# Routed-expert phase: paired tile order with shared weight slots, and scatter-add ordering split over two semaphores with a table-driven wait

A Trainium2 kernel in raw Bass, reviewed for correctness before it was run.

## The reference

~~~python
import numpy as np
import jax
import jax.numpy as jnp
def _softmax(x, axis=-1):
    return jax.nn.softmax(x, axis=axis)
def _gelu(x):
    return jax.nn.gelu(x, approximate=True)
def _silu(x):
    return jax.nn.silu(x)
def _sigmoid(x):
    return jax.nn.sigmoid(x)
def _layernorm(x, axis=-1, eps=1e-05):
    m = jnp.mean(x, axis=axis, keepdims=True)
    v = jnp.var(x, axis=axis, keepdims=True)
    return (x - m) / jnp.sqrt(v + eps)
def _scatter_add(tgt, idx, src, axis=0):
    return tgt.at[idx].add(src)
def _segment_sum(src, seg, n):
    return jax.ops.segment_sum(src, seg, n)
kernel_name = 'mk_adaln_ffn_d1_seqx_r8_98e348'
def setup_inputs(seed: int=0):
    np.random.seed(seed)
    _w = jnp.asarray
    def _rec_inputs():
        import jax
        import jax.numpy as jnp
        _rk = jax.random.key(seed)
        x = -7.109e-05 + 0.9999 * jax.random.normal(jax.random.fold_in(_rk, 1), (128, 32, 256), jnp.float32)
        _lenS = 32 - jax.random.randint(jax.random.fold_in(_rk, 7), (128,), 0, max(1, 32 // 4) + 1, jnp.int32)
        _lenS2 = 32 - jax.random.randint(jax.random.fold_in(_rk, 8), (128,), 0, max(1, 32 // 4) + 1, jnp.int32)
        itok_B_1_198 = jax.random.randint(jax.random.fold_in(_rk, 11), (128,), 1, 199, jnp.int32)
        return (x, itok_B_1_198)
    x, itok_B_1_198 = _rec_inputs()
    def _L0_cond_setup():
        import jax, jax.numpy as jnp
        import numpy as np
        B, C, T = (128, 32, 256)
        S, D = (200, 32)
        key = jax.random.key(seed)
        k1, k2, k3 = jax.random.split(key, 3)
        x = jax.random.normal(k1, (B, C, T), dtype=jnp.float32)
        conditions = jax.random.randint(k2, (B,), 0, S, dtype=jnp.int64)
        weights = jax.random.normal(k3, (S, C, D), dtype=jnp.float32) / jnp.sqrt(jnp.float32(C))
        return {'x': x, 'conditions': conditions, 'weights': weights}
    _L0_cond_all = _L0_cond_setup()
    _L0_cond_in = {k: v for k, v in _L0_cond_all.items() if k in ('weights',)}
    del _L0_cond_all
    def _L0_ffn_setup():
        import jax, jax.numpy as jnp
        import numpy as np
        H, LAT, INTER, E, G, TOPK_G, TOP_K = (256, 128, 128, 32, 4, 2, 8)
        SHARED_INTER = 512
        ROUTED_SCALE = 2.5
        B, S = (2, 128)
        def relu2(x):
            return jnp.square(jax.nn.relu(x))
        key = jax.random.key(seed)
        ks = jax.random.split(key, 9)
        w = 0.02
        return {'hidden_states': jax.random.normal(ks[0], (B, S, H), jnp.float32), 'gate_w': jax.random.normal(ks[1], (E, H), jnp.float32) * w, 'gate_bias': jax.random.normal(ks[2], (E,), jnp.float32) * w, 'fc1_w': jax.random.normal(ks[3], (LAT, H), jnp.float32) * w, 'fc2_w': jax.random.normal(ks[4], (H, LAT), jnp.float32) * w, 'w1': jax.random.normal(ks[5], (E, INTER, LAT), jnp.float32) * w, 'w2': jax.random.normal(ks[6], (E, LAT, INTER), jnp.float32) * w, 'shared_up_w': jax.random.normal(ks[7], (SHARED_INTER, H), jnp.float32) * w, 'shared_down_w': jax.random.normal(ks[8], (H, SHARED_INTER), jnp.float32) * w}
    _L0_ffn_all = _L0_ffn_setup()
    _L0_ffn_in = {k: v for k, v in _L0_ffn_all.items() if k in ('gate_w', 'gate_bias', 'fc1_w', 'fc2_w', 'w1', 'w2', 'shared_up_w', 'shared_down_w')}
    del _L0_ffn_all
    return {'x': x, 'itok_B_1_198': itok_B_1_198, 'L0_cond_weights': _L0_cond_in['weights'], 'L0_ffn_gate_w': _L0_ffn_in['gate_w'], 'L0_ffn_gate_bias': _L0_ffn_in['gate_bias'], 'L0_ffn_fc1_w': _L0_ffn_in['fc1_w'], 'L0_ffn_fc2_w': _L0_ffn_in['fc2_w'], 'L0_ffn_w1': _L0_ffn_in['w1'], 'L0_ffn_w2': _L0_ffn_in['w2'], 'L0_ffn_shared_up_w': _L0_ffn_in['shared_up_w'], 'L0_ffn_shared_down_w': _L0_ffn_in['shared_down_w']}
def reference(x, itok_B_1_198, L0_cond_weights, L0_ffn_gate_w, L0_ffn_gate_bias, L0_ffn_fc1_w, L0_ffn_fc2_w, L0_ffn_w1, L0_ffn_w2, L0_ffn_shared_up_w, L0_ffn_shared_down_w):
    import jax
    import jax.numpy as jnp
    def _L0_cond_ref(x, conditions, weights):
        import jax, jax.numpy as jnp
        import numpy as np
        B, C, T = (128, 32, 256)
        S, D = (200, 32)
        w = weights[conditions]
        return jnp.einsum('bct,bcd->bdt', x, w)
    def _L0_ffn_ref(hidden_states, gate_w, gate_bias, fc1_w, fc2_w, w1, w2, shared_up_w, shared_down_w):
        import jax, jax.numpy as jnp
        import numpy as np
        H, LAT, INTER, E, G, TOPK_G, TOP_K = (256, 128, 128, 32, 4, 2, 8)
        SHARED_INTER = 512
        ROUTED_SCALE = 2.5
        B, S = (2, 128)
        def relu2(x):
            return jnp.square(jax.nn.relu(x))
        orig_shape = hidden_states.shape
        x = hidden_states.reshape(-1, H)
        T = x.shape[0]
        logits = jnp.einsum('th,eh->te', x.astype(jnp.float32), gate_w)
        scores = jax.nn.sigmoid(logits)
        sb = scores + gate_bias
        grp = sb.reshape(T, G, E // G)
        group_scores = jax.lax.top_k(grp, 2)[0].sum(-1)
        _, gidx = jax.lax.top_k(group_scores, TOPK_G)
        gmask = jax.nn.one_hot(gidx, G, dtype=sb.dtype).sum(1)
        masked = jnp.where(gmask[:, :, None] > 0, grp, -jnp.inf).reshape(T, E)
        _, topi = jax.lax.top_k(masked, TOP_K)
        wsel = jnp.take_along_axis(scores, topi, axis=1)
        wsel = wsel / wsel.sum(-1, keepdims=True) * ROUTED_SCALE
        cw = jnp.zeros((T, E), jnp.float32).at[jnp.arange(T)[:, None], topi].add(wsel)
        x_lat = x @ fc1_w.T
        h = relu2(jnp.einsum('tl,eil->eti', x_lat, w1))
        h = h * cw.T[:, :, None]
        y_lat = jnp.einsum('eti,eli->tl', h, w2)
        routed = y_lat @ fc2_w.T
        shared = relu2(x @ shared_up_w.T) @ shared_down_w.T
        return (shared + routed).reshape(orig_shape)
    x = x + _L0_ffn_ref(_L0_cond_ref(x, itok_B_1_198, L0_cond_weights), L0_ffn_gate_w, L0_ffn_gate_bias, L0_ffn_fc1_w, L0_ffn_fc2_w, L0_ffn_w1, L0_ffn_w2, L0_ffn_shared_up_w, L0_ffn_shared_down_w)
    return x
_drawn_inputs = setup_inputs
def setup_inputs(seed=0):
    import zlib
    import numpy as np
    out = dict(_drawn_inputs(seed))
    spreads = {}
    factors = {'L0_ffn_gate_w': 8.0,
     'L0_ffn_gate_bias': 8.0,
     'L0_ffn_fc1_w': 8.0,
     'L0_ffn_fc2_w': 8.0,
     'L0_ffn_w1': 8.0,
     'L0_ffn_w2': 8.0,
     'L0_ffn_shared_up_w': 8.0,
     'L0_ffn_shared_down_w': 8.0}
    for name, (base, spread) in spreads.items():
        noise = np.random.default_rng([zlib.crc32(name.encode()), seed]).standard_normal(out[name].shape)
        drawn = base * np.exp(spread * noise) if base else spread * noise
        out[name] = jnp.asarray(drawn.astype(out[name].dtype))
    for name, factor in factors.items():
        out[name] = (out[name] * factor).astype(out[name].dtype)
    return out
~~~

## The kernel before

This version passed the check below.

Parts that the change does not touch are left out, as marked.

~~~python
from contextlib import ExitStack
import concourse.bass as bass
from concourse import mybir
B, C, H = 128, 32, 256
EXPERTS, LAT, INTER = 32, 128, 128
GROUPS, TOP_GROUPS, TOP_K = 4, 2, 8
GROUP_SIZE = EXPERTS // GROUPS
SHARED = 512
ROUTED_SCALE = 2.5
P = 128
TOKENS = B * C
BANK = 512
BT = BANK // P
BLOCKS = TOKENS // BANK
TILES = TOKENS // P
BATCH_TILE = P // C
HALVES = H // P
UNIT = 2 * BANK
SHARED_CHUNKS = SHARED // P
SHARED_UNITS = BLOCKS * 2
X_RING = 7
XC_RING = 4
SPLIT_ORDER = [1, 2, 0, 3]
ROWS_RING = 8
S_RING = 4
BATCH_BLOCKS = [2, 2, 2, 1, 1]
BATCHES = len(BATCH_BLOCKS)
FIRST_BLOCK = [sum(BATCH_BLOCKS[:n]) for n in range(BATCHES + 1)]
BATCH_OF = [k for k, n in enumerate(BATCH_BLOCKS) for _ in range(n)]
FIRST_TILE = [BT * n for n in FIRST_BLOCK]
NT = [BT * n for n in BATCH_BLOCKS]
NB = max(NT)
SCORES_RING = 4
SLOTS = TOKENS * TOP_GROUPS
BIG_TILES = SLOTS // BANK
SMALL_TILES = GROUPS - 1
X_TILES = BIG_TILES + SMALL_TILES
ROWS_OF = [BT] * BIG_TILES + [BT * (GROUPS - 1 - n) // GROUPS for n in range(SMALL_TILES)]
SIZE = [P * n for n in ROWS_OF]
PARTS = [-(-n // 2) for n in ROWS_OF]
PARTS_TO = [sum(PARTS[:n]) for n in range(X_TILES + 1)]
ADDS_TO = [sum(ROWS_OF[:n]) for n in range(X_TILES + 1)]
REGION = TOKENS + BANK
DUMMY = GROUPS * REGION
ROWS = DUMMY + BANK
ID = LAT + EXPERTS
ROW = ID + 1
PAIRS = GROUP_SIZE // 2
SHIFT = float(1 << 20)
BIG = 1e38
TAKEN = -3e38
TINY = 1e-30
INVERSE_ROOT = float(0x5f1ffff9)
STEP_LESS, STEP_ALL = 0.703952009, 1.68191391
WARM_UP = 80
DMA = 16
UP0 = 0
DOWN0 = UP0 + HALVES * SHARED
GF = LAT + EXPERTS
GF0 = DOWN0 + SHARED_CHUNKS * H
FC2_0 = GF0 + HALVES * GF
SMALL = FC2_0 + H
REST = SMALL - GF0
K0 = 0
TRI0 = K0 + GROUPS * BLOCKS
TILE0 = TRI0 + GROUPS * GROUPS
FIRST0 = TILE0 + BIG_TILES * GROUPS
REGION0 = FIRST0 + BIG_TILES
SMALL0 = REGION0 + GROUPS
INDEX0 = SMALL0 + SMALL_TILES
TABLE_CONSTS = INDEX0 + GROUPS
T_ROW, T_GROUP, T_NEED = (n * X_TILES for n in range(3))
T_PAD = 3 * X_TILES
TABLE = T_PAD + GROUPS
def adaln_ffn(nc, x, cond, cond_w, gate_b, ids, pad_rows, region, table_consts, up_w, down_w, rest_w, experts_raw, out):
    f32, f32r, i32 = mybir.dt.float32, mybir.dt.float32r, mybir.dt.int32
    ALU, ACT, AX = mybir.AluOpType, mybir.ActivationFunctionType, mybir.AxisListType
    x_rows = x.rearrange("b c h -> (b c) h").rearrange("(n p) h -> p n h", p=P)
    out_rows = out[0:TOKENS, :].rearrange("(n p) h -> p n h", p=P)
    cond_dram = nc.dram_tensor("cond_dram", (B, C, C), f32).ap()
    rows_dram = nc.dram_tensor("rows_dram", (ROWS, ROW), f32).ap()
    w_dram = nc.dram_tensor("w_dram", (GROUPS, P, PAIRS, 2, 2, 2 * P), f32).ap()
    s_dram = nc.dram_tensor("s_dram", (S_RING, EXPERTS * BANK), f32).ap()
    with ExitStack() as ctx:
        def sb(name, shape, dt=f32):
            return ctx.enter_context(nc.sbuf_tensor(name, shape, dt))
        def sem(name):
            return ctx.enter_context(nc.semaphore(name))
        def sems(name, n):
            return [sem(f"{name}{i}") for i in range(n)]
        x_in = sb("x_in", [P, X_RING, BT, H])
        cond_bd = sb("cond_bd", [P, TILES, P])
        scale_ring = cond_bd[:, :, :].rearrange("q n d -> q (n d)").rearrange("q (u t) -> q u t", u=PAIRS)
        cond_sb = sb("cond_sb", [P, 1], i32)
        xc_hi = sb("xc_hi", [P, XC_RING, HALVES, BANK], f32r)
        xc_lo = sb("xc_lo", [P, XC_RING, HALVES, BANK], f32r)
        small_hi = sb("small_hi", [P, SMALL], f32r)
        small_lo = sb("small_lo", [P, SMALL], f32r)
        w_ring = sb("w_ring", [P, 2, PAIRS, 2, 2, 2 * P], f32r)
        scaled = sb("scaled", [P, 2, UNIT])
        act_full = sb("act_full", [P, 2, UNIT])
# ... lines 102 to 127 left out
        first, count, second, group_score, rank_at, low, high = (
            sb(n, [P, NB, GROUPS])
            for n in ("first", "count", "second", "group_score", "rank_at", "low", "high"))
        group_gt, group_eq = (sb(n, [P, NB, GROUPS, GROUPS]) for n in ("group_gt", "group_eq"))
        total = sb("total", [P, NB])
# ... lines 133 to 142 left out
        t_skip = sb("t_skip", [1, GROUPS])
        t_past = sb("t_past", [1, BIG_TILES, GROUPS])
        t_jump = sb("t_jump", [1, BIG_TILES, GROUPS])
        t_rest, t_rank = (sb(n, [1, GROUPS]) for n in ("t_rest", "t_rank"))
        t_over, t_same = (sb(n, [1, GROUPS, GROUPS]) for n in ("t_over", "t_same"))
        t_spare = sb("t_spare", [1, 1])
        t_place = sb("t_place", [1, SMALL_TILES])
        t_is, t_part = (sb(n, [1, SMALL_TILES, GROUPS]) for n in ("t_is", "t_part"))
        t_group = sb("t_group", [1, X_TILES])
        t_row = sb("t_row", [1, X_TILES])
        table = sb("table", [1, TABLE], i32)
        raw_up = scaled[:, 0, :]
        raw_down = scaled[:, 1, :]
        raw_rest = act_full[:, 0, 0:REST]
        raw_experts = res[:, :, :]
        cond_rows = routing[:, :, :].rearrange("q a c -> q (a c)")
        h_banks = ctx.enter_context(nc.psum_tensor("h_banks", [P, 2, UNIT], f32))
        y_banks = ctx.enter_context(nc.psum_tensor("y_banks", [P, UNIT], f32))
        t_banks = ctx.enter_context(nc.psum_tensor("t_banks", [P, 2, BANK], f32))
        rank_ps = t_banks[:, 0, 2 * GF:2 * GF + NB * GROUPS].rearrange("q (n g) -> q n g", g=GROUPS)
        count_ps = t_banks[:, 1, 2 * GF:2 * GF + GROUPS]
        gf_tiles = t_banks[:, :, 0:2 * GF].rearrange("q a (m c) -> q a m c", c=GF)
        x_loaded = sems("x_loaded", X_RING)
        cond_idx_loaded = sem("cond_idx_loaded")
        bias_loaded = sem("bias_loaded")
# ... lines 168 to 172 left out
        cond_gathered = sem("cond_gathered")
        cond_stored = sems("cond_stored", 2)
        cond_loaded = sems("cond_loaded", 2)
        shared_stored = sems("shared_stored", X_RING)
        w_stored = [sems(f"w_stored{slot}_", 2) for slot in range(2)]
        dummy_stored = sem("dummy_stored")
        out_zeroed = sem("out_zeroed")
        pads_stored = sem("pads_stored")
        rows_scattered = sem("rows_scattered")
        rows_loaded = sems("rows_loaded", ROWS_RING)
        w_loaded = [sems(f"w_loaded{slot}_", PAIRS) for slot in range(2)]
        s_stored = sems("s_stored", S_RING)
        scale_loaded = sems("scale_loaded", PAIRS)
        out_added = sem("out_added")
        const_step = sem("const_step")
        consts_ready = sem("consts_ready")
        cond_zeroed = sem("cond_zeroed")
        ids_ready = sem("ids_ready")
        xc_ready = sem("xc_ready")
        lat_ready = sem("lat_ready")
        up_ready = sem("up_ready")
        down_done = sem("down_done")
        rank_ready = sem("rank_ready")
        x_transposed = sem("x_transposed")
        s_transposed = sem("s_transposed")
        h_ready = sem("h_ready")
        experts_done = sem("experts_done")
        fc2_done = sem("fc2_done")
        table_loaded = sem("table_loaded")
        wt_hi = sem("wt_hi")
        w_hi = sem("w_hi")
        xc_hi_ready = sem("xc_hi_ready")
        lat_copied = sem("lat_copied")
# ... lines 206 to 235 left out
        def pair(t, i, u):
            return t[:, u % 2, :].rearrange("q (m t) -> q m t", m=2)[:, :, 0:SIZE[i]]
        def three(w_hi, w_lo, v_hi, v_lo):
            return ((w_hi, v_hi), (w_lo, v_hi), (w_hi, v_lo))
        def tiles_of(k):
# ... lines 241 to 244 left out
        def _(sp):
            sp.dma_start(cond_sb[:, :], cond.rearrange("(b a) -> b a", a=1)).then_inc(cond_idx_loaded, DMA)
            def load_x(b):
                sp.dma_start(x_in[:, b % X_RING, :, :], x_rows[:, BT * b:BT * (b + 1), :])\
                    .then_inc(x_loaded[b % X_RING], DMA)
            def load_raw(g):
                if g > 0:
                    sp.wait_ge(w_hi, 2 * g)
                    sp.wait_ge(w_lo, 2 * g)
                sp.dma_start(raw_experts, experts_raw[g]).then_inc(raw_loaded, DMA)
            sp.dma_start(raw_rest, rest_w).then_inc(rest_loaded, DMA)
# ... lines 256 to 291 left out
            def store_split(g):
                for w in range(2):
                    sp.wait_ge(w_hi, 2 * g + w + 1)
                    sp.wait_ge(w_lo, 2 * g + w + 1)
                    sp.dma_start(w_dram[SPLIT_ORDER[g], :, :, w], w_ring[:, g % 2, :, w].bitcast(f32)).then_inc(w_stored[g % 2][w], DMA)
            def next_x(b):
                sp.wait_ge(shared_stored[b % X_RING], DMA)
# ... lines 299 to 306 left out
            store_shared(2)
            store_split(2)
            load_raw(3)
            store_shared(3)
            store_shared(4)
            row_of, group_of, need_of = [], [], []
            def load_rows(i):
                row_of.append(sp.value_load(table[0:1, T_ROW + i:T_ROW + i + 1], min_val=0, max_val=DUMMY))
                if i >= ROWS_RING:
                    sp.wait_ge(out_added, ADDS_TO[i - ROWS_RING + 1] * DMA)
                src = rows_dram[bass.ds(row_of[i], SIZE[i]), :].rearrange("(p j) c -> p j c", j=ROWS_OF[i])
                sp.dma_start(tile_rows[:, i % ROWS_RING, 0:ROWS_OF[i], :], src)\
                    .then_inc(rows_loaded[i % ROWS_RING], DMA)
            def read_group(i):
                group_of.append(sp.value_load(table[0:1, T_GROUP + i:T_GROUP + i + 1], min_val=0, max_val=GROUPS - 1))
                need_of.append(sp.value_load(table[0:1, T_NEED + i:T_NEED + i + 1], min_val=0, max_val=1))
            def load_weights(i, u):
                if i >= 2:
                    sp.wait_ge(experts_done, PAIRS * (i - 2) + u + 1)
                src = w_dram[bass.ds(group_of[i], 1), :, u].rearrange("a p w h c -> (a p) w h c")
                sp.dma_start(w_ring[:, i % 2, u].bitcast(f32), src, cond=need_of[i]).then_inc(w_loaded[i % 2][u], DMA)
            def load_scale(i, u):
                if i > 0:
                    sp.wait_ge(scaled_ready, PAIRS * (i - 1) + u + 1)
                if u == 0:
                    sp.wait_ge(s_stored[i % S_RING], (i // S_RING + 1) * DMA)
                of_group = s_dram[i % S_RING, 0:EXPERTS * SIZE[i]].rearrange("(g n) -> g n", g=GROUPS)
                src = of_group[bass.ds(group_of[i], 1), 2 * u * SIZE[i]:(2 * u + 2) * SIZE[i]]
                sp.dma_start(scale_ring[:, u, 0:2 * SIZE[i]], src.to_broadcast([P, 2 * SIZE[i]]))\
                    .then_inc(scale_loaded[u], DMA)
            sp.wait_ge(ends_ready, 1)
            for g in range(GROUPS):
                pad = sp.value_load(table[0:1, T_PAD + g:T_PAD + g + 1], min_val=g * REGION,
                                    max_val=g * REGION + TOKENS)
                sp.dma_start(rows_dram[bass.ds(pad, BANK), :], pad_rows).then_inc(pads_stored, DMA)
            def splits_stored(slot):
                for w in range(2):
                    sp.wait_ge(w_stored[slot][w], GROUPS // 2 * DMA)
            store_shared(5)
            sp.wait_ge(table_ready, 1)
            read_group(0)
            splits_stored(0)
            for u in range(PAIRS):
                load_weights(0, u)
            store_split(3)
            sp.wait_ge(pads_stored, GROUPS * DMA)
            sp.wait_ge(dummy_stored, DMA)
            sp.wait_ge(rows_scattered, scatters(BATCHES - 1))
            load_rows(0)
            load_rows(1)
            store_shared(6)
            for u in range(PAIRS):
                load_scale(0, u)
            read_group(1)
            splits_stored(1)
            for u in range(PAIRS):
                load_weights(1, u)
            for i in range(2, 4):
                load_rows(i)
            store_shared(7)
            for i in range(X_TILES):
                for u in range(PAIRS):
                    if u == 3 and i + 4 < X_TILES:
                        load_rows(i + 4)
                    if i + 1 < X_TILES:
                        if u == 0 and i > 0:
                            read_group(i + 1)
                        load_scale(i + 1, u)
                        if i > 0:
                            load_weights(i + 1, u)
            sp.wait_ge(out_added, ADDS_TO[X_TILES] * DMA)
        @block.gpsimd
        def _(pool):
            pool.memset(zero[:, :], 0.0).then_inc(const_step, 1)
            pool.memset(ident[:, :], 0.0).then_inc(const_step, 1)
            pool.memset(before[:, :, :], 0.0).then_inc(const_step, 1)
            pool.memset(tri[:, :], 0.0).then_inc(const_step, 1)
            pool.wait_ge(const_step, 4)
            pool.affine_select(out=ident[:, :], in_=ident[:, :], compare_op=ALU.not_equal, fill=1.0, base=0,
                               pattern=[[-1, P]], channel_multiplier=1).then_inc(consts_ready, 1)
            pool.wait_ge(cond_idx_loaded, DMA)
            pool.indirect_dma_start(
                cond_rows, None, cond_w.rearrange("s c d -> s (c d)"),
                bass.IndirectOffsetOnAxis(ap=cond_sb[:, 0:1], axis=0)).then_inc(cond_gathered, DMA)
            pool.memset(cond_bd[:, :, :], 0.0).then_inc(cond_zeroed, 1)
            pool.affine_select(out=before[:, :, :], in_=before[:, :, :], compare_op=ALU.is_ge, fill=1.0, base=0,
                               pattern=[[-1, GROUPS], [1, GROUPS]], channel_multiplier=0).then_inc(consts_ready, 1)
            pool.affine_select(out=tri[:, :], in_=tri[:, :], compare_op=ALU.is_ge, fill=1.0, base=0,
                               pattern=[[-1, P]], channel_multiplier=1).then_inc(consts_ready, 1)
            pool.memset(ones[:, :], 1.0).then_inc(consts_ready, 1)
            def set_ids(k):
                if k == 0:
                    pool.wait_ge(consts_loaded, 3 * DMA)
                pool.tensor_copy(payload[:, tiles_of(k), ID:ROW].bitcast(i32), ids_sb[:, tiles_of(k)].unsqueeze(2))\
                    .then_inc(ids_ready, 1)
            def scatter(k):
                pool.wait_ge(ids_ready, k + 1)
                pool.wait_ge(lat_copied, FIRST_BLOCK[k + 1])
                pool.wait_ge(s_ready, k + 1)
                pool.wait_ge(idx_ready, k + 1)
                for n in range(FIRST_TILE[k], FIRST_TILE[k + 1]):
                    if n == FIRST_TILE[k] + BT and k < 2:
                        pool.wait_ge(rows_scattered, TOP_GROUPS * n * DMA)
                    for which in range(TOP_GROUPS):
                        pool.indirect_dma_start(
                            rows_dram, bass.IndirectOffsetOnAxis(ap=slot_idx[:, which, n:n + 1], axis=0),
                            payload[:, n, :], None).then_inc(rows_scattered, DMA)
            for k in range(BATCHES):
                set_ids(k)
            for k in range(BATCHES):
                scatter(k)
            for b in range(BLOCKS):
                if b >= BLOCKS - X_RING:
                    pool.wait_ge(shared_stored[b % X_RING], (b // X_RING + 1) * DMA)
            pool.wait_ge(out_zeroed, 2 * DMA)
            for i in range(X_TILES):
                pool.wait_ge(rows_loaded[i % ROWS_RING], (i // ROWS_RING + 1) * DMA)
                if i > 0:
                    pool.wait_ge(out_added, ADDS_TO[i] * DMA)
                for j in range(ROWS_OF[i]):
                    if j % 2 == 0:
                        pool.wait_ge(res_ready, PARTS_TO[i] + j // 2 + 1)
                    pool.indirect_dma_start(
                        out, bass.IndirectOffsetOnAxis(ap=tile_rows[:, i % ROWS_RING, j, ID:ROW].bitcast(i32), axis=0),
                        res[:, i % 2, j * H:(j + 1) * H], None, compute_op=ALU.add).then_inc(out_added, DMA)
        @block.tensor
        def _(pe):
            pe.wait_ge(consts_ready, 1)
            for _ in range(WARM_UP):
                pe.transpose(y_banks[:, 0:P], ident[:, :], ident[:, :])
            turn = [0]
            slot_user = {}
            gates, ranks = [0], [0]
            def take_slot(kind, n):
# ... lines 441 to 446 left out
                slot_of[kind, n] = s
                return s
            def project(b):
                pe.wait_ge(x_loaded[b % X_RING], (b // X_RING + 1) * DMA)
# ... lines 451 to 536 left out
            def transpose_x(i):
                pe.wait_ge(rows_loaded[i % ROWS_RING], (i // ROWS_RING + 1) * DMA)
                pe.wait_ge(s_t_copied, min(i + 2, X_TILES) if i > 0 else 1)
                for j in range(ROWS_OF[i]):
                    last = pe.transpose(t_banks[:, 0, j * P:(j + 1) * P], tile_rows[:, i % ROWS_RING, j, 0:LAT], ident[:, :])
                last.then_inc(x_transposed, 1)
            def transpose_s(i):
                pe.wait_ge(s_rows_ready, i + 1)
                if i == 0:
                    pe.wait_ge(lat_copied, BLOCKS)
                    pe.wait_ge(scores_ready, BLOCKS)
                    pe.wait_ge(rank_read, BATCHES)
                else:
                    pe.wait_ge(x_hi_ready, max(1, i - 1))
                    pe.wait_ge(x_lo_ready, max(1, i - 1))
                if i == 2:
                    pe.wait_ge(s_t_copied, 2)
                pe.transpose(t_banks[0:ROWS_OF[i] * EXPERTS, 0, 0:P],
                             s_rows[:, i % 2, 0:ROWS_OF[i], :].rearrange("q j e -> q (j e)"),
                             ident[:, :])\
                    .then_inc(s_transposed, 1)
            def experts_up(i, u):
                if u == 0:
                    pe.wait_ge(x_hi_ready, i + 1)
                    pe.wait_ge(x_lo_ready, i + 1)
                if i < 2:
                    pe.wait_ge(w_hi, 2 * (GROUPS - 1 + i))
                    pe.wait_ge(w_lo, 2 * (GROUPS - 1 + i))
                pe.wait_ge(w_loaded[i % 2][u], (i // 2 + 1) * DMA)
                s = take_slot("e", PAIRS * i + u)
                for m in range(2):
                    e = slice(m * P, (m + 1) * P)
                    terms = three(w_ring[:, i % 2, u, 0, 0, e], w_ring[:, i % 2, u, 0, 1, e],
                                  x_hi[:, i % 2, 0:SIZE[i]], x_lo[:, i % 2, 0:SIZE[i]])
                    for n, (w, v) in enumerate(terms):
                        last = pe.matmul(h_banks[:, s, m * BANK:m * BANK + SIZE[i]], w, v, start=n == 0, stop=n == 2)
                last.then_inc(h_ready, 1)
            def experts_down(i, u):
                unit = unit_of(i, u)
                if u == 0:
                    if i >= 2:
                        pe.wait_ge(y_hi_ready, i - 1)
                        pe.wait_ge(y_lo_ready, i - 1)
                    else:
                        pe.wait_ge(shared_added, BLOCKS)
                pe.wait_ge(act_hi_ready, unit + 1)
                y = y_banks[:, (i % 2) * BANK:(i % 2) * BANK + SIZE[i]]
                for n in range(3):
                    if n == 2:
                        pe.wait_ge(act_lo_ready, unit + 1)
                    for m in range(2):
                        e = slice(m * P, (m + 1) * P)
                        w = w_ring[:, i % 2, u, 1, 1 if n == 1 else 0, e]
                        v = (act_lo if n == 2 else act_hi)[:, u % 2, m * BANK:m * BANK + SIZE[i]]
                        last = pe.matmul(y, w, v, start=u == 0 and n == 0 and m == 0,
                                         stop=u == PAIRS - 1 and n == 2 and m == 1)
                last.then_inc(experts_done, 1)
            def fc2(i, part):
                if part == 0:
                    pe.wait_ge(y_hi_ready, i + 1)
                    pe.wait_ge(y_lo_ready, i + 1)
                if i == 0 and part == 0:
                    pe.wait_ge(table_ready, 1)
                else:
                    pe.wait_ge(res_ready, PARTS_TO[i] + part)
                for m in range(min(2, ROWS_OF[i] - 2 * part)):
                    cols = slice((2 * part + m) * P, (2 * part + m + 1) * P)
                    terms = three(y_hi[:, cols], y_lo[:, cols],
                                  small_hi[:, FC2_0:FC2_0 + H], small_lo[:, FC2_0:FC2_0 + H])
                    for n, (v, w) in enumerate(terms):
                        last = pe.matmul(t_banks[:, 1, m * H:(m + 1) * H], v, w, start=n == 0, stop=n == 2)
                last.then_inc(fc2_done, 1)
# ... lines 609 to 684 left out
        def _(act):
            def round_small(loaded, dst, src):
                act.wait_ge(loaded, DMA)
                act.activation(dst, src, ACT.Copy).then_inc(wt_hi, 1)
            act.wait_ge(const_step, 1)
            act.activation(table_load[:, :], zero[:, :], ACT.Sigmoid).then_inc(table_loaded, 1)
# ... lines 691 to 719 left out
            def round_weights(g):
                act.wait_ge(raw_loaded, (g + 1) * DMA)
                for w in range(2):
                    if g >= 2:
                        act.wait_ge(w_stored[g % 2][w], DMA)
                    act.activation(w_ring[:, g % 2, :, w, 0, :], raw_experts[:, w, :].rearrange("q (u c) -> q u c", u=PAIRS), ACT.Copy).then_inc(w_hi, 1)
            def square(i, u):
                n = PAIRS * i + u
                unit = unit_of(i, u)
                act.wait_ge(scaled_ready, n + 1)
                if n >= 2:
                    act.wait_ge(experts_done, n - 1)
                else:
                    act.wait_ge(down_done, SHARED_UNITS - 1 + n)
# ... lines 734 to 736 left out
            def round_x(i):
                act.wait_ge(x_transposed, i + 1)
                if i >= 2:
                    act.wait_ge(h_ready, PAIRS * (i - 1))
                act.activation(x_hi[:, i % 2, 0:SIZE[i]], t_banks[:, 0, 0:SIZE[i]], ACT.Copy).then_inc(x_hi_ready, 1)
            def gather_s(i):
                act.wait_ge(rows_loaded[i % ROWS_RING], (i // ROWS_RING + 1) * DMA)
                if i >= 2:
                    act.wait_ge(s_transposed, i - 1)
                act.activation(s_rows[:, i % 2, 0:ROWS_OF[i], :], tile_rows[:, i % ROWS_RING, 0:ROWS_OF[i], LAT:ID],
                               ACT.Copy).then_inc(s_rows_ready, 1)
            def copy_s(i):
                act.wait_ge(s_transposed, i + 1)
                if i >= 2:
                    act.wait_ge(s_stored[(i - 2) % S_RING], ((i - 2) // S_RING + 1) * DMA)
                act.activation(s_t[0:ROWS_OF[i] * EXPERTS, i % 2, 0:P], t_banks[0:ROWS_OF[i] * EXPERTS, 0, 0:P],
                               ACT.Copy).then_inc(s_t_copied, 1)
            def store_s(i):
                act.wait_ge(s_t_copied, i + 1)
                dst = s_dram[i % S_RING, 0:EXPERTS * SIZE[i]].rearrange("(e j t) -> j e t", e=EXPERTS, t=P)
                act.dma_start(dst, s_t[0:ROWS_OF[i] * EXPERTS, i % 2, 0:P]).then_inc(s_stored[i % S_RING], DMA)
            def round_y(i):
                act.wait_ge(experts_done, PAIRS * (i + 1))
                if i > 0:
                    act.wait_ge(fc2_done, PARTS_TO[i])
                act.activation(y_hi[:, 0:SIZE[i]], y_banks[:, (i % 2) * BANK:(i % 2) * BANK + SIZE[i]], ACT.Copy)\
                    .then_inc(y_hi_ready, 1)
            def copy_res(i, part):
                act.wait_ge(fc2_done, PARTS_TO[i] + part + 1)
                if i >= 2 and part == 0:
                    act.wait_ge(out_added, ADDS_TO[i - 1] * DMA)
                n = min(2, ROWS_OF[i] - 2 * part) * H
                act.activation(res[:, i % 2, part * BANK:part * BANK + n], t_banks[:, 1, 0:n], ACT.Copy)\
                    .then_inc(res_ready, 1)
            round_projection(0)
            round_projection(1)
            round_small(up_loaded, small_hi[:, UP0:DOWN0], raw_up)
            round_small(down_loaded, small_hi[:, DOWN0:GF0], raw_down)
            latent_and_scores(0)
            round_weights(0)
# ... lines 777 to 852 left out
        def _(dve):
            def rest_of_small(c, dst, src, hi):
                dve.wait_ge(wt_hi, c + 1)
                dve.tensor_tensor(dst, src, hi.bitcast(f32), ALU.subtract).then_inc(wt_lo, 1)
            def rest_of_projection(b):
                dve.wait_ge(xc_hi_ready, b + 1)
# ... lines 859 to 875 left out
            def rest_of_weights(g):
                for w in range(2):
                    dve.wait_ge(w_hi, 2 * g + w + 1)
                    dve.tensor_tensor(w_ring[:, g % 2, :, w, 1, :],
                                       raw_experts[:, w, :].rearrange("q (u c) -> q u c", u=PAIRS),
                                       w_ring[:, g % 2, :, w, 0, :].bitcast(f32), ALU.subtract).then_inc(w_lo, 1)
            steps = [0]
            def step(instruction):
# ... lines 884 to 921 left out
            def pick_groups(k):
# ... lines 923 to 936 left out
                dve.tensor_scalar(chosen[:, tiles_of(k), :].rearrange("q n g -> q (n g)"), per_group(count[:, 0:NT[k], :]),
                                  TOP_GROUPS - 0.5, None, ALU.is_lt).then_inc(chosen_ready, 1)
                step(dve.tensor_scalar(per_group(count[:, 0:NT[k], :]), per_group(count[:, 0:NT[k], :]), TOP_GROUPS - 0.5, -BIG,
                                       ALU.is_gt, ALU.mult))
# ... lines 941 to 962 left out
            def combine_weights(k):
# ... lines 964 to 970 left out
                dve.scalar_tensor_tensor(cw[:, 0:NT[k], :], work[:, 0:NT[k], :], ROUTED_SCALE,
                                         total[:, 0:NT[k]].unsqueeze(2).to_broadcast([P, NT[k], EXPERTS]),
                                         ALU.mult, ALU.mult).then_inc(cw_ready, 1)
            def roots(k):
                dve.wait_ge(cw_ready, k + 1)
# ... lines 976 to 1001 left out
            def slot_of_token(k):
# ... lines 1003 to 1010 left out
                step(dve.tensor_scalar(slot_idx[:, 0, tiles_of(k)], at[:, 0, 0:NT[k]], SHIFT, None, ALU.add))
                dve.tensor_scalar(slot_idx[:, 1, tiles_of(k)], at[:, 1, 0:NT[k]], -SHIFT, None, ALU.add).then_inc(idx_ready, 1)
                steps_done()
            def tile_table():
                def consts(first_column, shape):
                    n = 1
                    for s in shape:
# ... lines 1018 to 1065 left out
                steps_done()
                step(dve.tensor_reduce(t_row[:, BIG_TILES:X_TILES], t_is[:, :, :], AX.X, ALU.add))
                steps_done()
                step(dve.tensor_scalar(t_row[:, BIG_TILES:X_TILES], t_row[:, BIG_TILES:X_TILES], float(DUMMY), None,
                                       ALU.add))
                step(dve.tensor_tensor(t_tri[:, :, :], t_n[:, :].unsqueeze(1).to_broadcast([1, GROUPS, GROUPS]),
                                       consts(TRI0, (GROUPS, GROUPS)), ALU.mult))
                step(dve.tensor_scalar(t_skip[:, :], t_n[:, :], -float(BANK), float(REGION), ALU.mult, ALU.add))
                steps_done()
                step(dve.tensor_reduce(t_end[:, :], t_tri[:, :, :], AX.X, ALU.add))
                steps_done()
                every = [1, BIG_TILES, GROUPS]
                step(dve.tensor_tensor(t_past[:, :, :], consts(TILE0, (BIG_TILES, GROUPS)),
                                       t_end[:, :].unsqueeze(1).to_broadcast(every), ALU.is_ge))
                steps_done()
                step(dve.tensor_reduce(t_group[:, 0:BIG_TILES], t_past[:, :, :], AX.X, ALU.add))
                step(dve.tensor_tensor(t_jump[:, :, :], t_past[:, :, :],
                                       t_skip[:, :].unsqueeze(1).to_broadcast(every), ALU.mult))
                steps_done()
                step(dve.tensor_reduce(t_row[:, 0:BIG_TILES], t_jump[:, :, :], AX.X, ALU.add))
                step(dve.tensor_scalar(t_group[:, :], t_group[:, :], float(GROUPS - 1), None, ALU.min))
                steps_done()
                step(dve.tensor_tensor(t_row[:, 0:BIG_TILES], t_row[:, 0:BIG_TILES], consts(FIRST0, (BIG_TILES,)),
                                       ALU.add))
                step(dve.tensor_scalar(table[:, T_GROUP:T_GROUP + X_TILES], t_group[:, :], 1.0, None, ALU.mult))
                step(dve.tensor_tensor(table[:, T_NEED:T_NEED + 2], t_group[:, 0:2],
                                       consts(INDEX0, (GROUPS,))[:, 0:GROUPS:GROUPS - 1], ALU.not_equal))
                step(dve.tensor_tensor(table[:, T_NEED + 2:T_NEED + X_TILES], t_group[:, 2:X_TILES],
                                       t_group[:, 0:X_TILES - 2], ALU.not_equal))
                steps_done()
                dve.tensor_scalar(table[:, T_ROW:T_ROW + X_TILES], t_row[:, :], float(DUMMY), None, ALU.min)\
                    .then_inc(table_ready, 1)
            def relu_and_scale(i, u):
                n = PAIRS * i + u
                dve.wait_ge(h_ready, n + 1)
                dve.wait_ge(scale_loaded[u], (i + 1) * DMA)
                dve.wait_ge(act_full_ready, unit_of(i, u) - 1)
                h = h_banks[:, slot_of["e", n], :].rearrange("q (m t) -> q m t", m=2)[:, :, 0:SIZE[i]]
                scale = scale_ring[:, u, 0:2 * SIZE[i]].rearrange("q (m t) -> q m t", m=2)
                dve.scalar_tensor_tensor(pair(scaled, i, u), h, 0.0, scale, ALU.max, ALU.mult).then_inc(scaled_ready, 1)
            def rest_of_x(i):
                dve.wait_ge(x_hi_ready, i + 1)
# ... lines 1108 to 1214 left out
def kernel(x, itok_B_1_198, L0_cond_weights, L0_ffn_gate_w, L0_ffn_gate_bias, L0_ffn_fc1_w, L0_ffn_fc2_w,
           L0_ffn_w1, L0_ffn_w2, L0_ffn_shared_up_w, L0_ffn_shared_down_w):
    import numpy as np
    import concourse.bacc as bacc
    from concourse.bass_utils import run_bass_kernel_spmd
    def by_partition(w, n):
        return np.asarray(w).T.reshape(n, P, -1).transpose(1, 0, 2).reshape(P, -1)
    gate_and_fc1 = np.concatenate([np.asarray(L0_ffn_fc1_w), np.asarray(L0_ffn_gate_w)], axis=0)
    rest_w = np.concatenate([by_partition(gate_and_fc1, HALVES), by_partition(L0_ffn_fc2_w, 1)], axis=1)
    experts = np.stack([np.asarray(L0_ffn_w1), np.asarray(L0_ffn_w2)])
    experts = experts.reshape(2, GROUPS, GROUP_SIZE, P, P).transpose(1, 4, 0, 2, 3)
    ids = np.arange(TOKENS, dtype=np.int32).reshape(TILES, P).T
    pad_rows = np.zeros((BANK, ROW), np.int32)
    pad_rows[:, ID] = TOKENS + np.arange(BANK, dtype=np.int32)
    group = np.arange(GROUPS)
    tile = np.array([n // 2 if n % 2 == 0 else BIG_TILES - 1 - n // 2 for n in range(BIG_TILES)])
    table_consts = np.concatenate([
        np.tile(BANK * (np.arange(BLOCKS) + 1), GROUPS), (group[None, :] <= group[:, None]).reshape(-1),
        np.repeat(tile, GROUPS), BANK * tile, REGION * group, np.arange(SMALL_TILES), group]).astype(np.float32)[None, :]
    given = {"x": x, "cond": np.asarray(itok_B_1_198).astype(np.int32), "cond_w": L0_cond_weights,
             "gate_b": L0_ffn_gate_bias, "ids": ids, "pad_rows": pad_rows.view(np.float32),
             "region": np.broadcast_to((REGION * group).astype(np.float32), (P, GROUPS)), "table_consts": table_consts,
             "up_w": by_partition(L0_ffn_shared_up_w, HALVES),
             "down_w": by_partition(L0_ffn_shared_down_w, SHARED_CHUNKS), "rest_w": rest_w,
             "experts_raw": experts.reshape(GROUPS, P, 2, GROUP_SIZE * P)[SPLIT_ORDER]}
    nc = bacc.Bacc("TRN2", target_bir_lowering=False, num_devices=1)
    arrays, args = {}, {}
    for name, value in given.items():
        a = np.ascontiguousarray(value)
        arrays[f"in_{name}"] = a
        args[name] = nc.dram_tensor(f"in_{name}", a.shape, mybir.dt.from_np(a.dtype), kind="ExternalInput").ap()
    out = nc.dram_tensor("out_x", (TOKENS + BANK, H), mybir.dt.float32, kind="ExternalOutput").ap()
    adaln_ffn(nc, **args, out=out)
    result = run_bass_kernel_spmd(nc, [arrays], core_ids=[0])
    return result.results[0]["out_x"][0:TOKENS].reshape(B, C, H)
~~~

## The change

The change processes big tiles in pairs that use the same half of `w_ring`. Two neighbouring tiles usually belong to one expert group, so the second can skip its weight load while the other half is prefetched. Rows of one group name each token once, so the scatter-adds of an odd tile may overlap those of the even tile before it when the groups match. To allow that, `out_added` becomes one semaphore per tile parity, and the table carries for each odd tile the count of even adds that Pool must wait for.

~~~diff
--- before.py
+++ after.py
@@ -38,9 +38,13 @@
 ROWS_OF = [BT] * BIG_TILES + [BT * (GROUPS - 1 - n) // GROUPS for n in range(SMALL_TILES)]
 SIZE = [P * n for n in ROWS_OF]
 PARTS = [-(-n // 2) for n in ROWS_OF]
 PARTS_TO = [sum(PARTS[:n]) for n in range(X_TILES + 1)]
-ADDS_TO = [sum(ROWS_OF[:n]) for n in range(X_TILES + 1)]
+SLOT = [n // 2 % 2 for n in range(BIG_TILES)] + [n % 2 for n in range(SMALL_TILES)]
+BEFORE = [max((m for m in range(n) if SLOT[m] == SLOT[n]), default=None) for n in range(X_TILES)]
+USES = [SLOT[:n + 1].count(SLOT[n]) for n in range(X_TILES)]
+def adds_to(n, parity):
+    return sum(ROWS_OF[m] for m in range(n) if m % 2 == parity)
 REGION = TOKENS + BANK
 DUMMY = GROUPS * REGION
 ROWS = DUMMY + BANK
 ID = LAT + EXPERTS
@@ -67,12 +71,15 @@
 FIRST0 = TILE0 + BIG_TILES * GROUPS
 REGION0 = FIRST0 + BIG_TILES
 SMALL0 = REGION0 + GROUPS
 INDEX0 = SMALL0 + SMALL_TILES
-TABLE_CONSTS = INDEX0 + GROUPS
+LEAST0 = INDEX0 + GROUPS
+MORE0 = LEAST0 + BIG_TILES // 2
+TABLE_CONSTS = MORE0 + BIG_TILES // 2
 T_ROW, T_GROUP, T_NEED = (n * X_TILES for n in range(3))
 T_PAD = 3 * X_TILES
-TABLE = T_PAD + GROUPS
+T_ADDS = T_PAD + GROUPS
+TABLE = T_ADDS + BIG_TILES // 2
 def adaln_ffn(nc, x, cond, cond_w, gate_b, ids, pad_rows, region, table_consts, up_w, down_w, rest_w, experts_raw, out):
     f32, f32r, i32 = mybir.dt.float32, mybir.dt.float32r, mybir.dt.int32
     ALU, ACT, AX = mybir.AluOpType, mybir.ActivationFunctionType, mybir.AxisListType
     x_rows = x.rearrange("b c h -> (b c) h").rearrange("(n p) h -> p n h", p=P)
@@ -149,8 +156,9 @@
         t_place = sb("t_place", [1, SMALL_TILES])
         t_is, t_part = (sb(n, [1, SMALL_TILES, GROUPS]) for n in ("t_is", "t_part"))
         t_group = sb("t_group", [1, X_TILES])
         t_row = sb("t_row", [1, X_TILES])
+        t_other = sb("t_other", [1, BIG_TILES // 2])
         table = sb("table", [1, TABLE], i32)
         raw_up = scaled[:, 0, :]
         raw_down = scaled[:, 1, :]
         raw_rest = act_full[:, 0, 0:REST]
@@ -182,9 +190,9 @@
         rows_loaded = sems("rows_loaded", ROWS_RING)
         w_loaded = [sems(f"w_loaded{slot}_", PAIRS) for slot in range(2)]
         s_stored = sems("s_stored", S_RING)
         scale_loaded = sems("scale_loaded", PAIRS)
-        out_added = sem("out_added")
+        out_added = sems("out_added", 2)
         const_step = sem("const_step")
         consts_ready = sem("consts_ready")
         cond_zeroed = sem("cond_zeroed")
         ids_ready = sem("ids_ready")
@@ -312,20 +320,21 @@
             row_of, group_of, need_of = [], [], []
             def load_rows(i):
                 row_of.append(sp.value_load(table[0:1, T_ROW + i:T_ROW + i + 1], min_val=0, max_val=DUMMY))
                 if i >= ROWS_RING:
-                    sp.wait_ge(out_added, ADDS_TO[i - ROWS_RING + 1] * DMA)
+                    sp.wait_ge(out_added[i % 2], adds_to(i - ROWS_RING + 1, i % 2) * DMA)
                 src = rows_dram[bass.ds(row_of[i], SIZE[i]), :].rearrange("(p j) c -> p j c", j=ROWS_OF[i])
                 sp.dma_start(tile_rows[:, i % ROWS_RING, 0:ROWS_OF[i], :], src)\
                     .then_inc(rows_loaded[i % ROWS_RING], DMA)
             def read_group(i):
                 group_of.append(sp.value_load(table[0:1, T_GROUP + i:T_GROUP + i + 1], min_val=0, max_val=GROUPS - 1))
                 need_of.append(sp.value_load(table[0:1, T_NEED + i:T_NEED + i + 1], min_val=0, max_val=1))
             def load_weights(i, u):
-                if i >= 2:
-                    sp.wait_ge(experts_done, PAIRS * (i - 2) + u + 1)
+                if BEFORE[i] is not None:
+                    sp.wait_ge(experts_done, PAIRS * BEFORE[i] + u + 1)
                 src = w_dram[bass.ds(group_of[i], 1), :, u].rearrange("a p w h c -> (a p) w h c")
-                sp.dma_start(w_ring[:, i % 2, u].bitcast(f32), src, cond=need_of[i]).then_inc(w_loaded[i % 2][u], DMA)
+                sp.dma_start(w_ring[:, SLOT[i], u].bitcast(f32), src, cond=need_of[i])\
+                    .then_inc(w_loaded[SLOT[i]][u], DMA)
             def load_scale(i, u):
                 if i > 0:
                     sp.wait_ge(scaled_ready, PAIRS * (i - 1) + u + 1)
                 if u == 0:
@@ -358,10 +367,8 @@
             for u in range(PAIRS):
                 load_scale(0, u)
             read_group(1)
             splits_stored(1)
-            for u in range(PAIRS):
-                load_weights(1, u)
             for i in range(2, 4):
                 load_rows(i)
             store_shared(7)
             for i in range(X_TILES):
@@ -371,11 +378,11 @@
                     if i + 1 < X_TILES:
                         if u == 0 and i > 0:
                             read_group(i + 1)
                         load_scale(i + 1, u)
-                        if i > 0:
-                            load_weights(i + 1, u)
-            sp.wait_ge(out_added, ADDS_TO[X_TILES] * DMA)
+                        load_weights(i + 1, u)
+            for parity in range(2):
+                sp.wait_ge(out_added[parity], adds_to(X_TILES, parity) * DMA)
         @block.gpsimd
         def _(pool):
             pool.memset(zero[:, :], 0.0).then_inc(const_step, 1)
             pool.memset(ident[:, :], 0.0).then_inc(const_step, 1)
@@ -418,18 +425,25 @@
             for b in range(BLOCKS):
                 if b >= BLOCKS - X_RING:
                     pool.wait_ge(shared_stored[b % X_RING], (b // X_RING + 1) * DMA)
             pool.wait_ge(out_zeroed, 2 * DMA)
+            pool.wait_ge(table_ready, 1)
+            adds_of_even = [pool.value_load(table[0:1, T_ADDS + n:T_ADDS + n + 1], min_val=DMA,
+                                            max_val=adds_to(2 * n + 1, 0) * DMA) for n in range(BIG_TILES // 2)]
             for i in range(X_TILES):
                 pool.wait_ge(rows_loaded[i % ROWS_RING], (i // ROWS_RING + 1) * DMA)
-                if i > 0:
-                    pool.wait_ge(out_added, ADDS_TO[i] * DMA)
+                if i < BIG_TILES and i % 2 == 1:
+                    pool.wait_ge(out_added[0], adds_of_even[i // 2])
+                elif i > 0:
+                    for parity in range(2):
+                        if adds_to(i, parity) > 0:
+                            pool.wait_ge(out_added[parity], adds_to(i, parity) * DMA)
                 for j in range(ROWS_OF[i]):
                     if j % 2 == 0:
                         pool.wait_ge(res_ready, PARTS_TO[i] + j // 2 + 1)
                     pool.indirect_dma_start(
                         out, bass.IndirectOffsetOnAxis(ap=tile_rows[:, i % ROWS_RING, j, ID:ROW].bitcast(i32), axis=0),
-                        res[:, i % 2, j * H:(j + 1) * H], None, compute_op=ALU.add).then_inc(out_added, DMA)
+                        res[:, i % 2, j * H:(j + 1) * H], None, compute_op=ALU.add).then_inc(out_added[i % 2], DMA)
         @block.tensor
         def _(pe):
             pe.wait_ge(consts_ready, 1)
             for _ in range(WARM_UP):
@@ -558,16 +572,16 @@
             def experts_up(i, u):
                 if u == 0:
                     pe.wait_ge(x_hi_ready, i + 1)
                     pe.wait_ge(x_lo_ready, i + 1)
-                if i < 2:
-                    pe.wait_ge(w_hi, 2 * (GROUPS - 1 + i))
-                    pe.wait_ge(w_lo, 2 * (GROUPS - 1 + i))
-                pe.wait_ge(w_loaded[i % 2][u], (i // 2 + 1) * DMA)
+                if BEFORE[i] is None:
+                    pe.wait_ge(w_hi, 2 * (GROUPS - 1 + SLOT[i]))
+                    pe.wait_ge(w_lo, 2 * (GROUPS - 1 + SLOT[i]))
+                pe.wait_ge(w_loaded[SLOT[i]][u], USES[i] * DMA)
                 s = take_slot("e", PAIRS * i + u)
                 for m in range(2):
                     e = slice(m * P, (m + 1) * P)
-                    terms = three(w_ring[:, i % 2, u, 0, 0, e], w_ring[:, i % 2, u, 0, 1, e],
+                    terms = three(w_ring[:, SLOT[i], u, 0, 0, e], w_ring[:, SLOT[i], u, 0, 1, e],
                                   x_hi[:, i % 2, 0:SIZE[i]], x_lo[:, i % 2, 0:SIZE[i]])
                     for n, (w, v) in enumerate(terms):
                         last = pe.matmul(h_banks[:, s, m * BANK:m * BANK + SIZE[i]], w, v, start=n == 0, stop=n == 2)
                 last.then_inc(h_ready, 1)
@@ -585,9 +599,9 @@
                     if n == 2:
                         pe.wait_ge(act_lo_ready, unit + 1)
                     for m in range(2):
                         e = slice(m * P, (m + 1) * P)
-                        w = w_ring[:, i % 2, u, 1, 1 if n == 1 else 0, e]
+                        w = w_ring[:, SLOT[i], u, 1, 1 if n == 1 else 0, e]
                         v = (act_lo if n == 2 else act_hi)[:, u % 2, m * BANK:m * BANK + SIZE[i]]
                         last = pe.matmul(y, w, v, start=u == 0 and n == 0 and m == 0,
                                          stop=u == PAIRS - 1 and n == 2 and m == 1)
                 last.then_inc(experts_done, 1)
@@ -763,9 +777,9 @@
                     .then_inc(y_hi_ready, 1)
             def copy_res(i, part):
                 act.wait_ge(fc2_done, PARTS_TO[i] + part + 1)
                 if i >= 2 and part == 0:
-                    act.wait_ge(out_added, ADDS_TO[i - 1] * DMA)
+                    act.wait_ge(out_added[i % 2], adds_to(i - 1, i % 2) * DMA)
                 n = min(2, ROWS_OF[i] - 2 * part) * H
                 act.activation(res[:, i % 2, part * BANK:part * BANK + n], t_banks[:, 1, 0:n], ACT.Copy)\
                     .then_inc(res_ready, 1)
             round_projection(0)
@@ -1087,12 +1101,25 @@
                 steps_done()
                 step(dve.tensor_tensor(t_row[:, 0:BIG_TILES], t_row[:, 0:BIG_TILES], consts(FIRST0, (BIG_TILES,)),
                                        ALU.add))
                 step(dve.tensor_scalar(table[:, T_GROUP:T_GROUP + X_TILES], t_group[:, :], 1.0, None, ALU.mult))
-                step(dve.tensor_tensor(table[:, T_NEED:T_NEED + 2], t_group[:, 0:2],
+                step(dve.tensor_tensor(table[:, T_NEED:T_NEED + 4:2], t_group[:, 0:4:2],
                                        consts(INDEX0, (GROUPS,))[:, 0:GROUPS:GROUPS - 1], ALU.not_equal))
-                step(dve.tensor_tensor(table[:, T_NEED + 2:T_NEED + X_TILES], t_group[:, 2:X_TILES],
-                                       t_group[:, 0:X_TILES - 2], ALU.not_equal))
+                step(dve.tensor_tensor(t_other[:, :], t_group[:, 1:BIG_TILES:2], t_group[:, 0:BIG_TILES:2], ALU.not_equal))
+                step(dve.tensor_tensor(table[:, T_NEED + 4:T_NEED + BIG_TILES:2], t_group[:, 4:BIG_TILES:2],
+                                       t_group[:, 1:BIG_TILES - 3:2], ALU.not_equal))
+                step(dve.tensor_tensor(table[:, T_NEED + BIG_TILES:T_NEED + BIG_TILES + 2],
+                                       t_group[:, BIG_TILES:BIG_TILES + 2],
+                                       t_group[:, BIG_TILES - 3:BIG_TILES:2], ALU.not_equal))
+                step(dve.tensor_tensor(table[:, T_NEED + BIG_TILES + 2:T_NEED + X_TILES],
+                                       t_group[:, BIG_TILES + 2:X_TILES], t_group[:, BIG_TILES:BIG_TILES + 1],
+                                       ALU.not_equal))
+                steps_done()
+                step(dve.tensor_scalar(table[:, T_NEED + 1:T_NEED + BIG_TILES:2], t_other[:, :], 1.0, None, ALU.mult))
+                step(dve.tensor_tensor(t_other[:, :], t_other[:, :], consts(MORE0, (BIG_TILES // 2,)), ALU.mult))
+                steps_done()
+                step(dve.tensor_tensor(table[:, T_ADDS:T_ADDS + BIG_TILES // 2], t_other[:, :],
+                                       consts(LEAST0, (BIG_TILES // 2,)), ALU.add))
                 steps_done()
                 dve.tensor_scalar(table[:, T_ROW:T_ROW + X_TILES], t_row[:, :], float(DUMMY), None, ALU.min)\
                     .then_inc(table_ready, 1)
             def relu_and_scale(i, u):
@@ -1226,12 +1253,14 @@
     ids = np.arange(TOKENS, dtype=np.int32).reshape(TILES, P).T
     pad_rows = np.zeros((BANK, ROW), np.int32)
     pad_rows[:, ID] = TOKENS + np.arange(BANK, dtype=np.int32)
     group = np.arange(GROUPS)
-    tile = np.array([n // 2 if n % 2 == 0 else BIG_TILES - 1 - n // 2 for n in range(BIG_TILES)])
+    tile = np.array([n // 4 * 2 + n % 2 if SLOT[n] == 0 else BIG_TILES - 1 - n // 4 * 2 - n % 2 for n in range(BIG_TILES)])
+    least = np.array([max(adds_to(2 * n, 0), 1) * DMA for n in range(BIG_TILES // 2)])
+    more = np.array([adds_to(2 * n + 1, 0) * DMA for n in range(BIG_TILES // 2)]) - least
     table_consts = np.concatenate([
         np.tile(BANK * (np.arange(BLOCKS) + 1), GROUPS), (group[None, :] <= group[:, None]).reshape(-1),
-        np.repeat(tile, GROUPS), BANK * tile, REGION * group, np.arange(SMALL_TILES), group]).astype(np.float32)[None, :]
+        np.repeat(tile, GROUPS), BANK * tile, REGION * group, np.arange(SMALL_TILES), group, least, more]).astype(np.float32)[None, :]
     given = {"x": x, "cond": np.asarray(itok_B_1_198).astype(np.int32), "cond_w": L0_cond_weights,
              "gate_b": L0_ffn_gate_bias, "ids": ids, "pad_rows": pad_rows.view(np.float32),
              "region": np.broadcast_to((REGION * group).astype(np.float32), (P, GROUPS)), "table_consts": table_consts,
              "up_w": by_partition(L0_ffn_shared_up_w, HALVES),
~~~

## The check

The check is the build for the chip, then a run in the instruction-level simulator with its race detector on. The run must end, and the outputs must be finite and agree with the reference within bounds. The ways it can end:

A. it passes
B. a data race: two accesses to the same memory (SBUF, PSUM or DRAM) that nothing orders, a PSUM bank conflict among them
C. a semaphore race: a wait that different increments can meet, or an increment or clear that is not ordered with a wait and can change what the wait sees
D. deadlock or hang: instructions wait on each other for ever, whether the build finds the cycle, the simulator stops, or the run times out
E. NaN or inf turns up in an output or on the way
F. wrong values: finite, but they differ from the reference by more than the check allows
G. a read of memory that was never written or still holds another tile's data, or an access out of bounds
H. the build refuses the kernel: no space, an operand or instruction that the hardware rules do not allow, or a check of the builder such as low-precision accumulation
I. the chip stops the program with an error

## The review, before the run

**Tile order and slots (safe).** `SLOT` is 0,0,1,1,… over 16 big tiles, then 0,1,0. The new `tile` array gives 0,1,15,14,2,3,13,12,…,9,8, which is a permutation of 0..15.

`BEFORE` is None for tiles 0 and 2. It is 0 for tile 1, 1 for tile 4, 11 for tile 14, 13 for tile 16, 15 for tile 17 and 16 for tile 18.

**Need flags (safe).** Tiles 0 and 2 compare with groups 0 and 3, which the last two splits leave in slots 0 and 1. Even tiles 4..14 compare with `t_group[:, 1:BIG_TILES - 3:2]`, that is 1..11, six elements on each side. Tiles 16 and 17 compare with 13 and 15, and tile 18 with 16. Odd tiles use `t_other`. All of these agree with `BEFORE`.

**Table arithmetic (safe).** The constants are appended in the order `LEAST0`, `MORE0`, eight each, and both size constants grow to match. In-place `t_other` after a reader is a same-engine WAR, a pattern already used on `count` in `pick_groups`. `steps_done()` separates every read after write, and the last write raises `table_ready`, which Pool now awaits.

**`w_ring` (safe).** `load_weights` waits `experts_done >= PAIRS * BEFORE[i] + u + 1`, so PE has finished both reads of that pair. `w_loaded[SLOT[i]][u]` reaches `USES[i] * DMA`, with one load in flight per semaphore. Slot 1 is first loaded for tile 2, after `splits_stored(1)`.

**Lost PE wait (safe).** Tile 1 no longer waits for `w_lo` 8, and `raw_experts` aliases `res`. SP's `store_split(3)` still waits for it before `load_rows(0)`, so `copy_res(0, 0)` stays ordered behind the split.

**Deadlock.** `experts_up(1, u)` now needs `experts_down(0, u)` earlier in PE order. This holds if downs trail ups by at most three units. The PE schedule is not shown. Two `h_banks` slots and two `act` slots make a short lag likely.

**`res` and `tile_rows` reuse (safe).** `adds_to(i - 1, i % 2)` covers tile i-2 and `adds_to(i - ROWS_RING + 1, i % 2)` covers tile i-8. Pool never issues the next tile of a parity before the previous one of that parity is complete, so these thresholds have one meaning.

**`out` rows (safe).** Even and small tiles wait for all earlier adds of both parities. An odd tile skips the wait only for the same group, whose token ids are disjoint; pad ids are unique too. Four adds of one tile already overlapped before.

**The register-valued wait (least trust).** `pool.wait_ge(out_added[0], adds_of_even[i // 2])` uses `least` when the groups match. For n ≥ 1, `least` is 64n. Pool has already seen that count before issuing tile 2n, so the wait is unambiguous.

For n = 0, `max(adds_to(2 * n, 0), 1) * DMA` gives 16. Tile 0 has just issued four indirect adds, each `.then_inc(out_added[i % 2], DMA)`, and no wait on that semaphore lies between them. A wait for 16 out of a possible 64 can be met by any one of the four.

The Trainium skill's page "DMA: Bandwidth & Descriptors" says that DMAs from one queue do not complete in order and that several in flight on one semaphore make a partial count ambiguous. The branch is very likely taken: tiles 0 and 1 are big tiles 0 and 1, and a group averages 2048 rows, or four tiles. Then `t_other` is 0 and the register holds 16.

No data depends on the outcome, so values would be right. A detector of semaphore races sees only the ambiguous wait. Every other visible DMA wait in the kernel is at a full total, on a semaphore per slot, or at a count that Pool has already seen before issuing more adds.

**Other risks.** Eight live Pool registers and a wait on a register value must be accepted by the build; `value_load` itself is already in use on SP. Numerics do not change.

Chances: A 0.33, B 0.04, C 0.47, D 0.06, E 0.01, F 0.03, G 0.01, H 0.04, I 0.01.

Forecast: C

## The result

The version failed with a semaphore race.

~~~text
SemaphoreRace: Pool (I-2565) waits for semaphore $158 out_added0 >= 16, which can be met by Pool (I-2552) (incremented it to 16) and also by Pool (I-2562) (incremented it to 64): on hardware the wait may pass after either.
~~~

## The repair

A later version passed the same check. Against the failing version:

~~~diff
--- before.py
+++ after.py
@@ -421,23 +421,24 @@
             for k in range(BATCHES):
                 set_ids(k)
             for k in range(BATCHES):
                 scatter(k)
             for b in range(BLOCKS):
                 if b >= BLOCKS - X_RING:
                     pool.wait_ge(shared_stored[b % X_RING], (b // X_RING + 1) * DMA)
             pool.wait_ge(out_zeroed, 2 * DMA)
             pool.wait_ge(table_ready, 1)
-            adds_of_even = [pool.value_load(table[0:1, T_ADDS + n:T_ADDS + n + 1], min_val=DMA,
-                                            max_val=adds_to(2 * n + 1, 0) * DMA) for n in range(BIG_TILES // 2)]
+            adds_of_even = [None] + [pool.value_load(table[0:1, T_ADDS + n:T_ADDS + n + 1], min_val=DMA,
+                                                     max_val=adds_to(2 * n + 1, 0) * DMA)
+                                     for n in range(1, BIG_TILES // 2)]
             for i in range(X_TILES):
                 pool.wait_ge(rows_loaded[i % ROWS_RING], (i // ROWS_RING + 1) * DMA)
-                if i < BIG_TILES and i % 2 == 1:
+                if 1 < i < BIG_TILES and i % 2 == 1:
                     pool.wait_ge(out_added[0], adds_of_even[i // 2])
                 elif i > 0:
                     for parity in range(2):
                         if adds_to(i, parity) > 0:
                             pool.wait_ge(out_added[parity], adds_to(i, parity) * DMA)
                 for j in range(ROWS_OF[i]):
                     if j % 2 == 0:
                         pool.wait_ge(res_ready, PARTS_TO[i] + j // 2 + 1)
                     pool.indirect_dma_start(
~~~

## Why

The fault is the threshold for tile 1's wait on tile 0's adds. In the failing version Pool reaches `i = 1` and executes `pool.wait_ge(out_added[0], adds_of_even[i // 2])` with entry 0 of the table column `T_ADDS`.

That entry is built from two host constants. `least = np.array([max(adds_to(2 * n, 0), 1) * DMA ...` gives, for n = 0, `adds_to(0, 0)` = 0, lifted by the `max` to 1, so 16. `more` gives 4 × 16 − 16 = 48. The Vector engine multiplies 48 by `t_other` and adds 16, so the register holds 16 when tiles 0 and 1 share a group, and 64 when they do not. The message shows the wait as `>= 16`, so the run took the shared-group case.

Only even tiles increment `out_added[0]`, and tile 0 is the first of them. `ROWS_OF[0]` is 4, so its four adds raise the semaphore to 16, 32, 48 and 64. No wait on `out_added` stands between them. Waits on `res_ready` hold back the first and third adds, but they say nothing about the completion of earlier adds. All four may therefore be in flight when Pool meets the wait for 16.

The tool names the add that brought the count to 16 and the one that brought it to 64. By this count they are tile 0's first and fourth. The wait does not identify which add has landed, and that is the reported race.

The entries for n ≥ 1 differ. `least` is then 64n, and Pool has already waited for exactly that count before tile 2n, in `pool.wait_ge(out_added[parity], adds_to(i, parity) * DMA)`. The low branch there is a wait that is already met before the new adds are issued. For n = 0 the corresponding count is zero, and the floor of one add turned an empty wait into a partial one.

The repair's deciding line is `if 1 < i < BIG_TILES and i % 2 == 1:`. It sends tile 1 to the `elif`, where parity 0 waits for `adds_to(1, 0) * DMA` = 64, and parity 1 is skipped because `adds_to(1, 1)` is 0. Only the completion of all four adds can give 64, so the wait has one meaning.

This cures the ambiguity. It gives up overlapping tile 1's adds with tile 0's when the groups match. Before the change the single semaphore made the same wait, `ADDS_TO[1] * DMA` = 64.

The new list, `[None] + [... for n in range(1, BIG_TILES // 2)]`, is a companion edit: it stops reading the unused entry and keeps the index `i // 2` right. By itself it would hand tile 1's wait `None` as its threshold. The table still computes entry 0, which nothing reads now.

Omitting tile 1's wait in the shared-group case would also remove this ambiguous wait, but that was not run. The evidence does not settle which of the later odd tiles took the low branch in the passing run.

## On a chip

The ambiguity is real on a chip: the Trainium skill's page "DMA: Bandwidth & Descriptors" says each transfer's engines post their increments separately, so a count of 16 with four adds in flight may even be a mix with no add complete. Harm to the output is unlikely, because the register holds 16 only when both tiles share a group and a group's rows should name each token once, while differing groups give 64. That part rests on the code, some of which is left out, and no chip run is shown.

## The review in hindsight

The forecast was right, and the deciding step was evaluating `max(adds_to(2 * n, 0), 1) * DMA` at n = 0 separately from the other entries. The review set 16 against a possible 64 and noted that no wait on that semaphore separates the four adds. It then estimated that a group averages four tiles, so tiles 0 and 1 would very likely share one; the message's `>= 16` bears that out.

One phrase was too narrow. The review said the wait "can be met by any one of the four". By the skill page it cites, single-engine increments from several adds can also make up 16 before any add is complete. The letter does not depend on this.

## What to carry to other kernels

When a wait's threshold comes from a table or a formula with a floor, evaluate the first entry by hand: a floor that replaces "nothing to wait for" by "one" can create a partial-count wait. For each DMA semaphore, compare the threshold with the increments that may be in flight at that point. Where several transfers share a semaphore, check whether the wait is for the full total of all that may have been issued on it by then, or for a count already confirmed before they were issued. Here a wait on which, by the code shown, no data should depend was still reported, because different increments could meet it.
